# A change to a kernel

A Trainium2 kernel in raw Bass. Each change is traced through the code before it is run; then its result is given, and at the end why.

## The kernel

This version passes the check below. Parts that the changes do not touch are left out, as marked.

~~~python
import math
from collections import namedtuple
from contextlib import ExitStack
import concourse.bass as bass
from concourse import mybir
ALU = mybir.AluOpType
ACT = mybir.ActivationFunctionType
AX = mybir.AxisListType
F32 = mybir.dt.float32
F32R = mybir.dt.float32r
I32 = mybir.dt.int32
BF16 = mybir.dt.bfloat16
P = 128
BANK = 512
HALF = 64
# ... lines 16 to 24 left out
        self.slot, self.nth, self.uses = dict(slot_of), {}, {}
        for unit, slot in slot_of:
# ... lines 27 to 30 left out
        self.eng, self.sem, self.per, self.n = eng, sem, per_step, 0
    def step(self, at):
        self.at, self.n = at, 0
# ... lines 34 to 43 left out
def counter(b, g, steps, ahead=0):
# ... lines 45 to 50 left out
def f32(ap):
    return ap.bitcast(F32)
Engines = namedtuple("Engines", "sync gpsimd tensor scalar vector")
Place = namedtuple("Place", "bank filled nth_filled drained nth_drained free nth_free")
class Map:
    def __init__(self, nc, stage, at):
        self.nc, self.stage, self.at = nc, stage, at
    def __call__(self, name, shape, dt=F32):
        t = self.nc.alloc_sbuf_tensor_at(self.stage + "_" + name, shape, dt, offset=self.at)
        self.at = -(-(self.at + (2 if dt is BF16 else 4) * math.prod(shape[1:])) // 32) * 32
# ... lines 61 to 63 left out
def make_identity(pool, ident, made):
    pool.memset(ident[:, :], 0.0).then_inc(made, 1)
    pool.wait_ge(made, 1)
    pool.affine_select(out=ident[:, :], in_=ident[:, :], compare_op=ALU.not_equal, fill=1.0, base=0,
                       pattern=[[-1, P]], channel_multiplier=1).then_inc(made, 1)
def self_attention(nc, ctx, at, psum, shared, x, norm_w, Wq, Wkv, Wo, q_gamma, k_gamma, acc, x1, ff_weights, ff_sum, ff_mean, ff_scale):
    B, N, DM = x.shape
    H, D = q_gamma.shape
    HG = H // GROUPS
    NP = HG // 2
    GC = HG * D
    KC = DM // P
    R = N // 2
# ... lines 77 to 85 left out
    assert all(w.shape[1] == WN for w in ff_flat) and WN % B == 0
    assert GC == BANK and D == HALF and R <= P and NP == 4
    def steps(order):
        return [(name.rstrip("+"), name.count("+")) for name in order.split()]
    def sem(name):
        return ctx.enter_context(nc.semaphore("sa_" + name))
    bank = {"P0": psum["P0"], "P1": psum["P1"], "P2": psum["T"], "SA": psum["SA"][:, 0:BANK], "SB": psum["SA"][:, BANK:2 * BANK],
            "O0": psum["SB"][:, 0:BANK], "O1": psum["SB"][:, BANK:2 * BANK]}
# ... lines 94 to 99 left out
    ident, zero = shared
# ... lines 101 to 103 left out
    w_hi = [in_held(f"w_hi{i}", [P, KC, GC], F32R) for i in range(3)]
    w_lo = [in_held(f"w_lo{i}", [P, KC, GC], F32R) for i in range(3)]
    stage = in_early("stage", [P, 2, KC, GC])
    ff_in = in_early("ff_in", [P, NW, WC])
    xin = in_early("xin", [R, 2, DM])
    x_sq = in_early("x_sq", [R, 2, DM])
    sq = in_early("sq", [R, 4, DM])
    xt_hi = in_early("xt_hi", [P, KC, N], F32R)
    xt_lo = in_early("xt_lo", [P, KC, N], F32R)
    qs = in_early("qs", [R, 2, GC])
    ks = in_early("ks", [R, 2, GC])
    assert in_early.at <= at["late"]
# ... lines 116 to 119 left out
    q_hi = in_late("q_hi", [P, NP, N], F32R)
    q_lo = in_late("q_lo", [P, NP, N], F32R)
    k_hi = in_late("k_hi", [P, NP, N], F32R)
    k_lo = in_late("k_lo", [P, NP, N], F32R)
    v_hi = in_late("v_hi", [R, 2, NP, VP], F32R)
    v_lo = in_late("v_lo", [R, 2, NP, VP], F32R)
    w_hi.append(in_late("w_hi3", [P, KC, GC], F32R))
    w_lo.append(in_late("w_lo3", [P, KC, GC], F32R))
    o_hi = in_late("o_hi", [P, NP, N], F32R)
    o_lo = in_late("o_lo", [P, NP, N], F32R)
    in_late.at = max(in_late.at, at["rows"])
    y = in_late("y", [R, 2, DM])
    assert in_late.at <= at["rows_end"]
    res = in_late("res", [R, 2, DM])
    sums = in_late("sums", [P, 2, N])
# ... lines 135 to 137 left out
    wnorm = in_late("wnorm", [P, KC])
    gam = in_late("gam", [P, 2, H // 2])
    ss = in_late("ss", [R, 2])
    guard = in_late("guard", [R, 2])
    rq = in_late("rq", [R, 2, HN])
    stats = in_late("stats", [R, 2, 6])
    mv = in_late("mv", [R, 2, 2])
    rs = in_late("rs", [R, 2])
    assert in_late.at <= at["small"]
    UNITS = """XT0 XT1 Q0 K0 Q1 K1 V0 T0 V1 T1 T2 T3""".split()
    units = [(u, f"P{i % 3}") for i, u in enumerate(UNITS)]
    units += [(f"S{h}", ("SA", "SB")[h % 2]) for h in range(HG)]
# ... lines 150 to 155 stand in the diff
    def ps(u):
        return bank[slot[u]]
    filled = {s: sem(f"filled_{s}") for s in bank}
    drained = {s: sem(f"drained_{s}") for s in bank}
# ... lines 160 to 165 stand in the diff
    w_done = sem("w_done")
    x_in = sem("x_in")
    res_in = sem("res_in")
    ss_done = sem("ss_done")
    rows_done = sem("rows_done")
    xt_hi_done = sem("xt_hi_done")
    sq_done = sem("sq_done")
    reduced = [sem("reduced0"), sem("reduced1")]
    norm_own = [sem("norm_own0"), sem("norm_own1")]
    front_scaled = sem("front_scaled")
    v_hi_done = sem("v_hi_done")
# ... lines 177 to 195 left out
    LAST_USES = ["Q1", "K1", "V1"]
    assert [u for u in UNITS if u in LAST_USES] == LAST_USES
    def weights_after(order):
        return {name: i for i, name in enumerate([name for name, n in order if name in LAST_USES])}
# ... lines 200 to 210 left out
    def drained_count(u, at):
        return at(plan.uses[slot[u]], plan.nth[u] + 2)
    def free_count(u, at):
        return at(plan.uses[slot[u]], plan.nth[u] + 1)
    def step_before(u, at):
        return at(plan.uses[slot[u]], 1)
    def sync(sp):
        sp.dma_start(wnorm[:, :], norm_w.rearrange("(k p) -> p k", p=P), allow_slow_non_contiguous=True).then_inc(consts, 16)
        for t, gamma in enumerate((q_gamma, k_gamma)):
            sp.dma_start(gam[:, t, :], gamma.rearrange("(p t) d -> (t d) p", t=2),
                         allow_slow_non_contiguous=True).then_inc(consts, 16)
        def load_weights(g, which):
            c0 = g * GC
            blocks = [Wq[:, c0:c0 + GC], Wkv[:, c0:c0 + GC], Wkv[:, H * D + c0:H * D + c0 + GC], Wo[c0:c0 + GC, :]]
            for i in which:
# ... lines 226 to 228 left out
                sp.dma_start(stage[:, n % 2], blocks[i].rearrange("(k p) n -> p k n", p=P)).then_inc(w_in[n % 2], 16)
        def load_rows(src, before):
            if before:
                sp.wait_ge(filled[slot["XT1"]], filled_count("XT1", before))
                sp.wait_ge(ss_done, before(2, 2))
            sp.dma_start(xin[:, :, :], src.rearrange("(c r) n -> r c n", r=R)).then_inc(x_in, 16)
        def row(t, b):
            return t[bass.ds(b, 1)].rearrange("o s n -> (o s) n")
        def load_feed_forward(b, before):
            if before:
                sp.wait_ge(ff_added, before(NW, NW))
            for m in range(NW):
                sp.dma_start(ff_in[:, m, :], ff_flat[m][:, bass.ds(b * WC + (WC if before else 0), WC)]).then_inc(ff_loaded[m], 16)
# ... lines 242 to 249 left out
        def store(g, b):
# ... lines 251 to 253 left out
            else:
                sp.wait_ge(drained[slot["Y1"]], drained_count("Y1", at))
# ... lines 256 to 275 left out
    def gpsimd(pool):
        make_identity(pool, ident, made)
# ... lines 278 to 282 left out
        ORDER = steps("""P1 P2 P3 B0 P4 P5 P6 P7 B1 B2 B3 P0+""")
        def split_weights(h, at):
            pool.wait_ge(p_hi_done, at(HG, h + 1))
            pool.tensor_tensor(p_lo[:, h % NB, :], pr[:, h % NB, :], f32(p_hi[:, h % NB, :]), ALU.subtract).then_inc(p_split, 1)
        def split_output(p, at):
            pool.wait_ge(drained[slot[f"O{p}"]], drained_count(f"O{p}", at))
            if p == 0:
                pool.wait_ge(drained[slot["Y1"]], step_before("Y1", at))
            pool.tensor_tensor(o_hi[:, p, :], o32[:, p % 2, :], zero[:, 0:1].to_broadcast([P, N]), ALU.add).then_inc(o_hi_done, 1)
            pool.wait_ge(o_hi_done, at(NP, p + 1))
            pool.tensor_tensor(o_lo[:, p, :], o32[:, p % 2, :], f32(o_hi[:, p, :]), ALU.subtract).then_inc(o_split, 1)
# ... lines 294 to 298 left out
        def step(b, g):
            batches = batches_of(b, g)
            for name, n in ORDER:
                if batches[n]:
                    do(name, batches[n][1])
        for b in range(-AHEAD, 0):
            step(b, 0)
        for g in range(GROUPS):
            with pool.Fori(0, looped(g)) as b:
                step(b, g)
            for b in range(looped(g), B if g + 1 < GROUPS else B - 1):
                step(b, g)
        return lambda name: do(name, counter(B - 1, GROUPS - 1, B))
# ... lines 312 to 325 stand in the diff
                for t in range(2):
                    if slot[f"XT{t}"] != slot[u]:
                        pe.wait_ge(drained[slot[f"XT{t}"]], drained_count(f"XT{t}", at))
            pe.wait_ge(drained[slot[u]], free_count(u, at))
            passes = [(xs, ws, k) for k in range(KC) for xs, ws in ((xt_hi, w_hi), (xt_hi, w_lo), (xt_lo, w_hi))]
            for n, (xs, ws, k) in enumerate(passes):
                mm = pe.matmul(ps(u)[0:R, :], xs[:, k, c * R:c * R + R], ws[i][:, k, :],
                               start=(n == 0), stop=(n == len(passes) - 1))
            mm.then_inc(filled[slot[u]], 1)
        def transpose_qk(u, at):
            p = int(u[1])
            pe.wait_ge(drained[slot[u]], free_count(u, at))
            if p == 0:
                for s in ("Q0", "K0"):
                    pe.wait_ge(drained[slot[s]], drained_count(s, at))
                pe.wait_ge(front_scaled, at(2, 2))
            elif p == NP // 2:
                for s in ("Q1", "K1"):
                    pe.wait_ge(drained[slot[s]], drained_count(s, at))
            for i, t in enumerate((qs, ks)):
                for c in range(2):
                    mm = pe.transpose(ps(u)[:, i * N + c * R:i * N + c * R + R], t[:, c, p * P:p * P + P], ident[0:R, 0:R])
            mm.then_inc(filled[slot[u]], 1)
        def scores(p, at):
            heads = [f"S{2 * p + odd}" for odd in range(2)]
            for u in heads:
                pe.wait_ge(drained[slot[u]], free_count(u, at))
            pe.wait_ge(drained[slot[f"T{p}"]], drained_count(f"T{p}", at))
            products = ((k_hi, q_hi), (k_hi, q_lo), (k_lo, q_hi))
            for c in range(2):
                for n, (kt, qt) in enumerate(products):
                    for odd, u in enumerate(heads):
                        of = slice(HALF * odd, HALF * odd + HALF)
                        mm = pe.matmul(ps(u)[0:R, c * N:c * N + N], kt[of, p, c * R:c * R + R], qt[of, p, :],
                                       start=(n == 0), stop=(n == len(products) - 1))
                        if c == 1 and n == len(products) - 1:
                            mm.then_inc(filled[slot[u]], 1)
        def values(h, at):
            u = f"O{h // 2}"
            if h % 2 == 0:
                pe.wait_ge(drained[slot[u]], free_count(u, at))
            if h == 0:
                for s in {slot[t]: t for t in ("V0", "V1")}.values():
                    pe.wait_ge(drained[slot[s]], drained_count(s, at))
# ... lines 370 to 372 left out
            for n, (vs, pp, c) in enumerate(passes):
                mm = pe.matmul(ps(u)[:, (h % 2) * N:(h % 2) * N + N], vs[:, c, h // 2, at_v:at_v + P],
                               pp[:, h % NB, c * N:c * N + N], start=(n == 0), stop=(n == len(passes) - 1))
            if h % 2:
                mm.then_inc(filled[slot[u]], 1)
            else:
                mm.then_inc(even_done, 1)
        def project_out(c, at):
            u = f"Y{c}"
            pe.wait_ge(drained[slot[u]], free_count(u, at))
            passes = [(os, ws, p) for p in range(NP) for os, ws in ((o_hi, w_hi), (o_hi, w_lo), (o_lo, w_hi))]
            for n, (os, ws, p) in enumerate(passes):
                if c == 0 and n % 3 == 0:
                    pe.wait_ge(o_split, at(NP, p + 1))
# ... lines 387 to 398 stand in the diff
                project(name, at)
            elif name[0] == "S":
                scores(int(name[1]), at)
            elif name[0] == "O":
                values(int(name[1]), at)
            else:
                project_out(int(name[1]), at)
        def step(b, g):
            batches = batches_of(b, g)
            for name, n in ORDER:
                if batches[n]:
                    if name in WEIGHTS_FOR and isinstance(b, int) and (b + n) % B == 0:
                        pe.wait_ge(w_done, 4 * batches[n][0] + WEIGHTS_FOR[name])
                    elif name == "Y0":
# ... lines 413 to 421 left out
        def add_totals():
# ... lines 423 to 425 left out
            pe.matmul(bank["P2"][:, 0:NW], ones[:, :], ff_sum[:, :], start=True, stop=True).then_inc(ff_total, 1)
        def last(name):
            if name == "total":
                add_totals()
            else:
                if name == "Y0":
# ... lines 432 to 434 left out
    def scalar(act):
        def row_squares(at):
            act.wait_ge(x_in, at(16, 16))
            for c in range(2):
                act.activation(x_sq[:, c, :], xin[:, c, :], ACT.Square, accum_out=ss[:, c:c + 1]).then_inc(ss_done, 1)
        def head_squares(u, at):
            i, c = "QK".index(u[0]), int(u[1])
            act.wait_ge(filled[slot[u]], filled_count(u, at))
            act.activation(sq[:, 2 * c + i, :], ps(u)[0:R, :], ACT.Square).then_inc(sq_done, 1)
        def transposed_qk(g, u, at):
            p = int(u[1])
            act.wait_ge(filled[slot[u]], filled_count(u, at))
            act.activation(q_hi[:, p, :], ps(u)[:, 0:N], ACT.Copy).then_inc(t_hi_done, 1)
            act.activation(k_hi[:, p, :], ps(u)[:, N:2 * N], ACT.Copy, scale=gam[:, 1, g * NP + p:g * NP + p + 1]).then_inc(t_hi_done, 1)
        def clamp(h, at):
            u = f"S{h}"
            act.wait_ge(filled[slot[u]], filled_count(u, at))
            act.activation(th[:, h % NB, :], ps(u)[0:R, 0:2 * N], ACT.Tanh, scale=1.0 / SOFTCLAMP).then_inc(drained[slot[u]], 1)
        def exponentials(h, at):
            act.wait_ge(drained[slot[f"S{h}"]], drained_count(f"S{h}", at))
            act.activation(pr[:, h % NB, :], th[:, h % NB, :], ACT.Exp, scale=SOFTCLAMP * float(D) ** -0.5).then_inc(p_done, 1)
        def weights_hi(h, at):
            act.wait_ge(p_done, at(HG, h + 1))
            act.activation(p_hi[:, h % NB, :], pr[:, h % NB, :], ACT.Copy).then_inc(p_hi_done, 1)
        def weight_sums(p, at):
            u = f"O{p}"
            act.wait_ge(filled[slot[u]], filled_count(u, at))
            if p >= 2:
                act.wait_ge(drained[slot[f"O{p - 2}"]], drained_count(f"O{p - 2}", at))
            act.activation(sums[0:HALF, p % 2, :], ps(u)[HALF:P, 0:N], ACT.Copy).then_inc(sums_done, 1)
            act.activation(sums[HALF:P, p % 2, :], ps(u)[0:HALF, N:2 * N], ACT.Copy).then_inc(sums_done, 1)
        def split_weights(n):
            i = n % 4
            act.wait_ge(w_in[n % 2], 16 * (n // 2 + 1))
            if i == 0:
                act.wait_ge(consts, 16 * 3)
            for k in range(KC):
# ... lines 472 to 481 stand in the diff
            act.wait_ge(norm_own[0], at(LINKS, LINKS))
            act.activation(pair_view(v_hi, c), ps(u)[0:R, :].rearrange("r (p t d) -> r p t d", t=2, d=D),
                           ACT.Copy, scale=rq[:, 0, 2 * HG + c:2 * HG + c + 1]).then_inc(v_hi_done, 1)
        def add_magnitudes(m, b):
            act.wait_ge(ff_loaded[m], counter(b, 0, B)(16, 16))
            act.activation(ff_in[:, m, :], ff_in[:, m, :], ACT.Abs,
                           accum_out=ff_part[:, m, bass.ds(b, 1)]).then_inc(ff_added, 1)
        def load_residual(g, b, at):
            act.wait_ge(drained[slot["Y1"]], step_before("Y1", at))
            if g:
                act.wait_ge(stored, counter(b, 0, B)(16, 32))
# ... lines 493 to 499 stand in the diff
                row_squares(at)
            elif name[0] == "W":
                if g == 0:
                    add_magnitudes(int(name[1]), b)
            elif name == "L":
                load_residual(g, b, at)
            elif name[0] == "X":
                transposed_x(name, at)
            elif name[0] == "T":
                transposed_qk(g, name, at)
            elif name[0] in "QK":
# ... lines 511 to 513 left out
        def step(b, g):
            batches = batches_of(b, g)
            for name, n in ORDER:
                if batches[n]:
                    if isinstance(b, int) and g * B + b + n == 0:
                        if name == "Q0":
                            split_weights(0)
                            split_weights(1)
                        elif name == "Q1":
                            split_weights(2)
                        elif name == "T0":
                            act.wait_ge(gam_ready, 2)
                    do(name, batches[n][0], b, batches[n][1])
                    if name == "T3" and isinstance(b, int) and g * B + b + n == 0:
# ... lines 528 to 532 left out
        for g in range(GROUPS):
# ... lines 534 to 537 left out
            if g + 1 < GROUPS:
                act.wait_ge(filled[slot["Y1"]], counter(B - 1, g, B)(plan.uses[slot["Y1"]], plan.nth["Y1"] + 1))
                split_weights(4 * (g + 1) + 3)
        return lambda name: do(name, GROUPS - 1, B - 1, counter(B - 1, GROUPS - 1, B))
    def vector(dve):
        ROWS = slice(2 * HG, 2 * HG + 2)
# ... lines 544 to 547 left out
        def head_norms(u, at):
            i, c = "QK".index(u[0]), int(u[1])
            dve.wait_ge(sq_done, at(4, SQUARED.index(u) + 1))
            dve.tensor_reduce(ssq[:, c, i * HG:i * HG + HG], sq[:, 2 * c + i, :].rearrange("r (h d) -> r h d", d=D),
                              AX.X, ALU.add).then_inc(reduced[c], 1)
# ... lines 553 to 564 left out
        def scale_heads(u, at, heads=slice(0, HG)):
            i, c = "QK".index(u[0]), int(u[1])
            dve.wait_ge(norm_own[c], at(LINKS, LINKS))
            rows = ps(u)[0:R, :].rearrange("r (h d) -> r h d", d=D)[:, heads, :]
            factors = rq[:, c, i * HG:i * HG + HG][:, heads]
            return dve.tensor_tensor((qs, ks)[i][:, c, :].rearrange("r (h d) -> r h d", d=D)[:, heads, :], rows,
                                     factors.unsqueeze(2).to_broadcast([R, heads.stop - heads.start, D]), ALU.mult)
        def scale_some(name, at):
            u = name[:2]
            if name[2:] == "a":
                scale_heads(u, at, slice(0, HG // 2)).then_inc(front_scaled, 1)
            elif name[2:] == "b":
                scale_heads(u, at, slice(HG // 2, HG)).then_inc(drained[slot[u]], 1)
            else:
                scale_heads(u, at).then_inc(drained[slot[u]], 1)
        def transposed_qk(g, u, at):
            p = int(u[1])
            dve.wait_ge(t_hi_done, at(2 * NP, 2 * p + 2))
            dve.tensor_tensor(q_lo[:, p, :], ps(u)[:, 0:N], f32(q_hi[:, p, :]), ALU.subtract)
            dve.scalar_tensor_tensor(k_lo[:, p, :], ps(u)[:, N:2 * N], gam[:, 1, g * NP + p:g * NP + p + 1], f32(k_hi[:, p, :]),
                                     ALU.mult, ALU.subtract).then_inc(drained[slot[u]], 1)
        def invert_sums(p, at):
            dve.wait_ge(sums_done, at(2 * NP, 2 * p + 2))
            dve.reciprocal(sums[:, p % 2, :], sums[:, p % 2, :]).then_inc(inverted, 1)
        def normalise(p, at):
            u = f"O{p}"
            dve.wait_ge(inverted, at(NP, p + 1))
            if p >= 2:
                dve.wait_ge(o_split, at(NP, p - 1))
            dve.tensor_tensor(o32[0:HALF, p % 2, :], ps(u)[0:HALF, 0:N], sums[0:HALF, p % 2, :], ALU.mult)
            dve.tensor_tensor(o32[HALF:P, p % 2, :], ps(u)[HALF:P, N:2 * N], sums[HALF:P, p % 2, :],
                              ALU.mult).then_inc(drained[slot[u]], 1)
        def add_residual(c, at):
# ... lines 598 to 601 left out
            dve.wait_ge(filled[slot[u]], filled_count(u, at))
            dve.tensor_tensor(y[:, c, :], ps(u)[0:R, :], res[:, c, :], ALU.add).then_inc(drained[slot[u]], 1)
        def layernorm_link(link, b):
# ... lines 605 to 607 left out
            if link == 0:
                for c in range(2):
                    dve.wait_ge(drained[slot[f"Y{c}"]], drained_count(f"Y{c}", counter(b, 1, B)))
# ... lines 611 to 620 left out
            else:
                for c in range(2):
                    dve.tensor_scalar(y[:, c, :], y[:, c, :], mv[:, c, 0:1], rs[:, c:c + 1], ALU.subtract, ALU.mult).then_inc(y_done, 1)
        for used in drained.values():
            dve.sem_inc(used, 1)
        dve.sem_inc(stored, 16)
        dve.wait_ge(consts, 16 * 3)
        dve.tensor_scalar(gam[:, :, :], gam[:, :, :], 1.0, float(D) ** 0.5, ALU.add, ALU.mult).then_inc(gam_ready, 1)
        dve.wait_ge(gam_ready, 1)
        dve.tensor_tensor(gam[:, 1, :], gam[:, 0, :], gam[:, 1, :], ALU.mult).then_inc(gam_ready, 1)
        dve.wait_ge(gam_ready, 2)
        def weights_lo(n):
            i = n % 4
            for k in range(KC):
                dve.wait_ge(w_hi_done, KC * n + k + 1)
                scale = 1.0 if i == 3 else wnorm[:, k:k + 1]
                lo = dve.scalar_tensor_tensor(w_lo[i][:, k, :], stage[:, n % 2, k, :], scale, f32(w_hi[i][:, k, :]), ALU.mult, ALU.subtract)
            lo.then_inc(w_done, 1)
# ... lines 639 to 646 stand in the diff
            rows = ps(u)[0:R, :].rearrange("r (p t d) -> r p t d", t=2, d=D)
            for t in range(2):
                at_v = slice(2 * D * t, 2 * D * t + D)
                lo = dve.scalar_tensor_tensor(v_lo[:, c, :, at_v], rows[:, :, t, :], rq[:, 0, 2 * HG + c:2 * HG + c + 1],
                                              f32(v_hi[:, c, :, at_v]), ALU.mult, ALU.subtract)
# ... lines 652 to 658 stand in the diff
            if name == "G":
                mean_squares(at)
            elif name[0] == "F":
                if g:
                    layernorm_link(int(name[1:]), b)
            elif name[0] == "X":
                transposed_x(name, at)
            elif name[0] == "T":
                transposed_qk(g, name, at)
            elif name[0] == "H":
                head_norms(name[1:], at)
# ... lines 670 to 675 left out
        def step(b, g):
            batches = batches_of(b, g)
            for name, n in ORDER:
                if batches[n] and not (isinstance(b, int) and g * B + b + n == GROUPS * B - 1 and name[0] in "ID") and not (
                        isinstance(b, int) and g * B + b == GROUPS * B - 2 and name[0] == "F"):
                    if isinstance(b, int) and g * B + b + n == 0:
                        if name == "HQ0":
# ... lines 683 to 687 left out
                    if name == "T3" and isinstance(b, int) and g * B + b + n == 0:
                        weights_lo(3)
                    if name == "Y1" and last_of_group(b, g, n):
# ... lines 691 to 695 left out
        for g in range(GROUPS):
# ... lines 697 to 700 left out
            if g == 0:
                dve.wait_ge(ff_added, NW * B)
                dve.tensor_reduce(ff_sum[:, :], ff_part[:, :, :], AX.X, ALU.add).then_inc(ff_summed, 1)
        def mean_magnitudes():
            dve.wait_ge(ff_total, 1)
            dve.tensor_scalar(ff_mean[:, :], bank["P2"][:, 0:NW], 1.0 / (P * WN), 1e-5, ALU.mult, ALU.max).then_inc(ff_meaned, 1)
# ... lines 707 to 717 left out
    def filled_last(u):
        return filled[slot[u]], filled_count(u, at_end)
    def drained_last(s):
        return drained[s], at_end(plan.uses[s], plan.uses[s] + 1)
    def free_for(u):
        return {"CT00": [drained_last("P0"), drained_last("P1")], "S0.0": [drained_last(s) for s in ("SA", "SB", "O0", "O1")],
                "T0.0": [drained_last("P2"), (ff_meaned, 1)], "O0": [(y_done, 2 * B)]}.get(u, [])
    return Engines(sync, gpsimd, tensor, scalar, vector), free_for, filled_last("V1"), (w_done, 4 * GROUPS), (ff_scaled, 1)
def cross_attention(nc, ctx_mem, mem, psum, shared, sa_free, sa_projected, sa_stage_free, ff_scaled, x1, ctx, Wq, Wk, Wv, Wo, bo, acc, x2, ff_held, ff_weights, ff_ternary, ff_scale):
    B, N, DM = x1.shape
    _, S, CD = ctx.shape
    H = Wq.shape[1] // HALF
    D = HALF
    HG = H // GROUPS
    NP = HG // 2
    GC = HG * D
    KC, CC = DM // P, CD // P
    R = N // 2
    J = 126
# ... lines 737 to 739 left out
    JN = [J] * (JC - 2) + [JL, J]
    JH = JC // 2
    SH = S // 2 + 1
    S1 = S - SH
    SK = S // 2
    VH = HG // 2
    VC = VH * D
    assert GC == BANK and R <= P and SH <= BANK and JC == 6 and SH % 2 == 0 and S % 2 == 0 and HG == 8 and KC == 4 and CC == 3
# ... lines 748 to 754 left out
    PB = 3
    def steps(order):
        return [(name.rstrip("+"), name.endswith("+")) for name in order.split()]
    def sem(name):
        return ctx_mem.enter_context(nc.semaphore("ca_" + name))
    ident, zero = shared
# ... lines 761 to 770 left out
    xin = in_held("xin", [R, 2, DM])
    assert in_held.at == mem["held"] + sum(2 * t.shape[1] for t in ff_held) and WC <= 2 * GC
    xt = in_early("xt", [P, 2, KC, N], F32R)
    xt_hi, xt_lo = xt[:, 0], xt[:, 1]
# ... lines 775 to 793 left out
    in_late.at = mem["rows"]
# ... lines 795 to 801 left out
    in_late.at = max(in_late.at, mem["small"])
# ... lines 803 to 810 left out
    UNITS = """XT0 XT1 CT00 Q0 CT01 CT02 CT10 CT11 V00 V01 V02 Q1 Q2 CT12 K00 K01 K10 K11 K20 K21 V03 Q3 V04 V05 V10 K30 K31
# ... lines 812 to 836 left out
    def ps(u, at):
        return psum[slot_of(u, at)]
    filled = {s: sem("filled_" + s) for s in psum}
    drained = {s: sem("drained_" + s) for s in psum}
# ... lines 841 to 854 left out
    xt_hi_done = sem("xt_hi_done")
# ... lines 856 to 885 left out
    def in_loop(u, at):
        s = slot_of(u, at)
        return Place(psum[s], filled[s], filled_count(u, at), drained[s], drained_count(u, at), drained[s], free_count(u, at))
    def at_end(u, at):
        for s, units in END_UNITS.items():
            if u in units:
# ... lines 892 to 894 left out
                elif s == plans[-1].slot[u]:
                    free = drained[s], free_count(u, at)
# ... lines 897 to 907 left out
    def drained_count(u, at):
        s = slot_of(u, at)
        return at(plan_of(at).uses[s], plan_of(at).nth[u] + 2) + more_before(s, at)
    def free_count(u, at):
        s = slot_of(u, at)
        return at(plan_of(at).uses[s], plan_of(at).nth[u] + 1) + more_before(s, at)
# ... lines 914 to 928 left out
        first, step = (D, D) if lo else (0, 3 * D)
# ... lines 930 to 958 left out
    def sync(sp):
        def load_weights(g, first, last):
            c0 = g * GC
            blocks = [Wq[:, c0:c0 + GC], Wk[:, c0:c0 + GC], Wv[:, c0:c0 + GC], Wo[c0:c0 + GC, :]]
            for at, (i, k) in enumerate(CHUNKS[g][first:last], first):
                n = g * W + at
                if g and at in EARLY:
                    sp.dma_start(waiting(n), blocks[i][k * P:k * P + P, :]).then_inc(spare_in, 16)
# ... lines 967 to 969 left out
                sp.dma_start(stage[:, n % 2, :], blocks[i][k * P:k * P + P, :]).then_inc(w_in[n % 2], 16)
        def load_x(src, before):
            if before:
                sp.wait_ge(xt_hi_done, before(2, 2))
            sp.dma_start(xin[:, :, :], src.rearrange("(c r) n -> r c n", r=R)).then_inc(x_in, 16)
# ... lines 975 to 981 left out
        def keep_x(n, at):
            sp.wait_ge(drained[slot_of("XT1", at)], drained_count("XT1", at))
            sp.dma_start(xt_kept[n], f32(xt[:, :, :, :])).then_inc(xt_stored, 16)
        def keep_context(n, at):
            for a, keys in enumerate(HALVES):
                u = f"CT{a}2"
                sp.wait_ge(drained[slot_of(u, at)], drained_count(u, at))
# ... lines 989 to 1016 left out
        def rest(ff_first, ff_second, ff_third):
            first = at_front
            sp.sem_inc(stored, 16)
# ... lines 1020 to 1025 left out
            for g in range(GROUPS):
                for b in range(B):
# ... lines 1028 to 1037 left out
                    elif b == B - 1:
                        sp.wait_ge(ff_out, 16 * NW * WB * GROUPS)
                        for bank in ("P0", "P1"):
                            sp.wait_ge(drained[bank], uses_in_all(bank) + 1)
# ... lines 1042 to 1063 left out
                    if b == WB and g + 1 < GROUPS:
                        sp.wait_ge(xt_hi_done, 2 * B)
# ... lines 1066 to 1076 left out
    def gpsimd(pool):
# ... lines 1078 to 1081 left out
        def split_output(p, at, place):
# ... lines 1083 to 1085 left out
            pool.wait_ge(o_summed, at(NP, p + 1))
            pool.tensor_tensor(o_hi[:, p, :], o32[:, p % 2, :], zero[:, 0:1].to_broadcast([P, N]), ALU.add).then_inc(o_hi_done, 1)
            pool.wait_ge(o_hi_done, at(NP, p + 1))
            pool.tensor_tensor(o_lo[:, p, :], o32[:, p % 2, :], f32(o_hi[:, p, :]), ALU.subtract).then_inc(o_split, 1)
        ORDER = steps("""B0 N4.1 N5.1 FR0 B1 FC0 N6.0 N7.0 FT0 N6.1 N7.1 FR1 B2 FC1 N0.0+ N1.0+ FT1 N0.1+ N1.1+ FR2 B3 FC2 KX N2.0+ N3.0+ FT2 N2.1+ N3.1+ N4.0+ N5.0+ KC""")
        def round_weights(m, at):
            pool.wait_ge(ff_in, at(16 * NW, 16 * (m + 1)))
            pool.sem_inc(ff_turns, 1)
            pool.tensor_scalar(ff_chunk, ff_chunk, ff_scale[:, m:m + 1], ROUND, ALU.mult, ALU.add).then_inc(ff_rounded, 1)
        def clip_weights(m, at):
            pool.wait_ge(ff_rounded, at(NW, m + 1))
            pool.sem_inc(ff_turns, 1)
            pool.tensor_scalar(ff_chunk, ff_chunk, ROUND - 1.0, ROUND + 1.0, ALU.max, ALU.min).then_inc(ff_clipped, 1)
        def ternary_weights(m, at):
            pool.wait_ge(ff_clipped, at(NW, m + 1))
            pool.sem_inc(ff_turns, 1)
            pool.tensor_scalar(ff_small, ff_chunk, -ROUND, None, ALU.add).then_inc(ff_done, 1)
        def load_kept_x(n, before):
            pool.wait_ge(xt_stored, 16 * B)
            pool.wait_ge(filled[slot_of("Q3", before)], filled_count("Q3", before))
            pool.dma_start(xt[:, :, :, :], xt_kept[n].rearrange("o p t k n -> (o p) t k n")).then_inc(kept_x_in, 16)
        def load_kept_context(n, before):
            for a in range(2):
                pool.wait_ge(ct_stored[a], 16 * B)
            for u in ("K31", "V15"):
                pool.wait_ge(filled[slot_of(u, before)], filled_count(u, before))
            for keys, loaded in zip((slice(0, JH * J), slice(JH * J, S)), kept_ctx_in):
                pool.dma_start(ct[:, :, :, keys], ct_kept[n, :, :, :, keys].rearrange("o p t k n -> (o p) t k n")).then_inc(loaded, 16)
        def do(name, at, place=in_loop):
# ... lines 1115 to 1118 left out
        def step(at, ahead, chunk=None, kept=None):
# ... lines 1120 to 1145 left out
    def tensor(pe):
        def passes(chunks, a_hi, a_lo, b_hi, b_lo):
            return [(k, a, b) for k in range(chunks) for a, b in ((a_hi, b_hi), (a_hi, b_lo), (a_lo, b_hi))]
        def after_split(source, u, at):
            if slot_of(source, at) != slot_of(u, at):
                pe.wait_ge(drained[slot_of(source, at)], drained_count(source, at))
        def transpose_x(u, at):
            t = int(u[2])
            pe.wait_ge(x_in, at(16, 16))
            for k in (2 * t, 2 * t + 1):
                for c in range(2):
                    col = (k % 2) * N + c * R
                    mm = pe.transpose(ps(u, at)[:, col:col + R], xin[:, c, k * P:k * P + P], ident[0:R, 0:R])
            return mm
        def kept_in(source, at):
            pe.wait_ge(kept_x_in if source == "x" else kept_ctx_in[source], at(16, 16) - 16 * B)
        def transpose_context(u, at):
# ... lines 1163 to 1167 left out
            for j in range(JH):
                n = JL if JH * a + j == JC - 1 else J
                mm = pe.transpose(ps(u, at)[:, j * J:j * J + n], ctx_in[0:n, JH * a + j, k * P:k * P + P], ident[0:n, 0:n])
            return mm
        def project_q(u, at):
# ... lines 1173 to 1178 left out
            for n, (k, ws, xs) in enumerate(todo):
                mm = pe.matmul(ps(u, at)[:, 0:N], ws[:, k, p * P:p * P + P], xs[:, k, :], start=(n == 0), stop=(n == len(todo) - 1))
            return mm
        def project_k(u, at):
# ... lines 1183 to 1188 left out
            for n, (k, ws, cs) in enumerate(todo):
                mm = pe.matmul(ps(u, at)[:, 0:SH], ws[:, k, p * P:p * P + P], cs[:, k, a * S1:a * S1 + SH],
                               start=(n == 0), stop=(n == len(todo) - 1))
            return mm
        def project_v(u, at):
# ... lines 1194 to 1199 left out
            for n, (k, cs, ws) in enumerate(todo):
                mm = pe.matmul(ps(u, at)[0:J, 0:VC], cs[:, k, J0[j]:J0[j] + J], ws[:, k, vh * VC:vh * VC + VC],
# ... lines 1202 to 1204 left out
        def unit(u, at):
            pe.wait_ge(drained[slot_of(u, at)], free_count(u, at))
            kinds[u[0]](u, at).then_inc(filled[slot_of(u, at)], 1)
        def scores(p, c, at):
# ... lines 1209 to 1215 left out
            for half in range(2):
                for n, (qs, ks) in enumerate(products):
                    for odd, u in enumerate(heads):
                        of = slice(HALF * odd, HALF * odd + HALF)
                        mm = pe.matmul(ps(u, at)[0:R, BANK * half:BANK * half + SH], qs[of, p, c * R:c * R + R],
# ... lines 1221 to 1223 left out
        def transpose_weights(h, t, at, place):
            to = place(f"T{h}.{t}", at)
# ... lines 1226 to 1228 left out
            for n, (j, c) in enumerate(BLOCKS[t]):
                mm = pe.transpose(to.bank[0:J, n * R:n * R + R], pr[:, h % PB, c, J0[j]:J0[j] + J], ident[0:R, 0:R])
            mm.then_inc(to.filled, 1)
        def values(h, at, place):
            to, source = place(f"O{h}", at), [place(f"T{h}.{t}", at) for t in range(3)]
# ... lines 1234 to 1240 left out
            for j in range(JC):
                mm = pe.matmul(to.bank[:, 0:2 * N], v_st[0:JN[j], j, h, :], big[0:JN[j], h % 2, j, :, :].rearrange("s l n -> s (l n)"),
                               start=(j == 0), stop=(j == JC - 1))
            mm.then_inc(to.filled, 1)
        def project_out(c, at, place):
            to = place(f"Y{c}", at)
            pe.wait_ge(to.free, to.nth_free)
            todo = passes(NP, o_hi, o_lo, w_hi[3], w_lo[3])
            for n, (p, os, ws) in enumerate(todo):
                if c == 0 and n % 3 == 0:
                    pe.wait_ge(o_split, at(NP, p + 1))
                mm = pe.matmul(to.bank[0:R, 0:DM], os[:, p, c * R:c * R + R], ws[:, p, :], start=(n == 0), stop=(n == len(todo) - 1))
            mm.then_inc(to.filled, 1)
        ORDER = steps("""XT0+ XT1+ S2.1 T3.0 CT00+ Q0+ T3.1 CT01+ O2 T3.2 CT02+ CT10+ S3.0 T4.0 CT11+ O3 T4.1 V00+ V01+ T4.2 S3.1 V02+
# ... lines 1255 to 1257 left out
        def do(name, at, place=in_loop):
# ... lines 1259 to 1268 left out
        def step(g, at, ahead, weights=0):
# ... lines 1270 to 1298 left out
    def scalar(act):
# ... lines 1300 to 1347 left out
        def lower_values(h, at, place):
            source = place(f"O{h}", at)
            act.wait_ge(source.filled, source.nth_filled)
            to, p = HALF * (h % 2), h // 2
# ... lines 1352 to 1354 left out
        ORDER = steps("""XT0+ XT1+ T3.0 CT00+ S4.1 Q0+ T3.1 CT01+ S5.1 O2 T3.2 CT02+ CT10+ T4.0 CT11+ S6.0 O3 T4.1 S7.0 V00+ V01+ T4.2
# ... lines 1356 to 1358 left out
        def do(name, at, place=in_loop):
# ... lines 1360 to 1397 left out
    def vector(dve):
# ... lines 1399 to 1493 left out
        ORDER = steps("""XT0+ XT1+ M4.1 T3.0 CT00+ M5.1 Q0+ T3.1 CT01+ R4.1 R5.1 O2 T3.2 CT02+ CT10+ M6.0 T4.0 CT11+ M7.0 O3 T4.1 R6.0
# ... lines 1495 to 1498 left out
        def do(name, at, g=None, b=None, place=in_loop):
# ... lines 1500 to 1580 left out
def feed_forward(nc, ctx, at, psum, ident, ca_free, held, x2, F, wt, wmean, out):
    M, DM = x2.shape
    KC, FC, FB = DM // P, F // P, F // BANK
    T = M // P
    OC = DM // P
    assert M % P == 0 and DM == BANK and FB == 4 and KC == 4
    def sem(name):
        return ctx.enter_context(nc.semaphore("ff_" + name))
# ... lines 1589 to 1594 left out
    xin = in_early("xin", [P, DM])
# ... lines 1596 to 1702 left out
    def tensor(pe):
        pe.sem_inc(y_filled, 1)
        def transpose_x(t):
            pe.wait_ge(xq_done, t + 2)
            pe.wait_ge(xqt_done, t)
            for k in range(KC):
                mm = pe.transpose(xt_ps[:, k * P:k * P + P], xq[:, k * P:k * P + P], ident_b[:, :])
            mm.then_inc(xt_filled, 1)
        def gate_up(t, first, blocks):
            if blocks[0] == 0:
                pe.wait_ge(xqt_done, t + 1)
            for f in blocks:
                for m, (done, used) in enumerate(((gate_filled, sg_done), (up_filled, h_done))):
                    if not first or f >= 2:
                        pe.wait_ge(used, FB * t + f - 1)
                    for k in range(KC):
                        mm = pe.matmul(gu_ps[(2 * f + m) % 4][:, :], xqt[:, k, :], wt[m][:, k * F + f * BANK:k * F + f * BANK + BANK],
                                       start=(k == 0), stop=(k == KC - 1))
                    mm.then_inc(done, 1)
        def transpose_h(t, first, blocks):
            for q in blocks:
# ... lines 1724 to 1727 left out
                for j in range(4 * q, 4 * q + 4):
                    mm = pe.transpose(ht_ps[q % 2][:, (j % 4) * P:(j % 4) * P + P], hq[:, j * P:j * P + P], ident_b[:, :])
                mm.then_inc(ht_filled, 1)
        def down(t, ahead=None):
            pe.wait_ge(y_summed, t + 1)
            for k in range(FC):
# ... lines 1734 to 1737 left out
                mm = pe.matmul(y_ps[:, :], hqt[:, k, :], wt[2][:, k * DM:k * DM + DM], start=(k == 0), stop=(k == FC - 1))
# ... lines 1739 to 1750 left out
        def tile(t, first=False, ahead=True):
# ... lines 1752 to 1815 left out
    def vector(dve):
        for used in (xq_done, y_summed):
            dve.sem_inc(used, 1)
        X = 5
        LN = 4
        H = 2 + 2
# ... lines 1822 to 1836 left out
        def hidden(t, f, first=False):
# ... lines 1838 to 1956 left out
def layers(nc, base, held, x, ctx_768, norm_w, Wq, Wkv, Wo, q_gamma, k_gamma, xWq, xWk, xWv, xWo, bo, acc1, x1, acc2, x2, weights,
           ternary, total, mean, scale, out):
    EARLY = 66208
    with ExitStack() as ctx:
# ... lines 1961 to 1967 left out
        psum = {s: ctx.enter_context(nc.psum_tensor(f"att_ps_{s}", [P, 2 * BANK], F32)) for s in ("SA", "SB")}
        psum.update({s: ctx.enter_context(nc.psum_tensor(f"att_ps_{s}", [P, BANK], F32)) for s in ("T", "O", "P0", "P1")})
# ... lines 1970 to 2033 left out
def decoder_layer(nc, x, ctx_768, norm_w, Wq, Wkv, Wo, q_gamma, k_gamma, xWq, xWk, xWv, xWo, bo, w_gate, w_up, w_down, out):
    def rows(name):
# ... lines 2036 to 2070 left out
~~~

## The check

Each version is built for the chip and then run in the instruction-level simulator with its race detector on. The run must end, and the outputs must be finite and agree with the reference within bounds. A version can fail by a data race, a semaphore race, a deadlock, NaN or inf, wrong values, a read of memory that it has not written, or a refusal by the build. The simulator fills memory that was never written with NaN and refuses most reads of bytes that still belong to an earlier tile.

## Change 1, to the kernel above

~~~diff
--- before.py
+++ after.py
@@ -150,6 +150,14 @@
     units += [(u, f"O{i % 2}") for i, u in enumerate([f"O{p}" for p in range(NP)] + ["Y0", "Y1"])]
     plan = Banks(units)
     slot = plan.slot
+    X_ROWS = {"XT0": slice(0, HALF), "XT1": slice(HALF, R)}
+    def x_columns(t, u):
+        rows = X_ROWS[u]
+        v = t[:, :, :]
+        return bass.AP(t, v.offset + rows.start, [v.ap[0], (R, 2 * KC), (1, rows.stop - rows.start)])
+    def x_blocks(u):
+        width = X_ROWS[u].stop - X_ROWS[u].start
+        return ps(u)[:, 0:2 * KC * width].rearrange("p (k n) -> p k n", n=width)
     def pair_view(t, c):
         v = t[:, c, :, :]
         return bass.AP(t, v.offset, [v.ap[0], (VP, NP), (2 * D, 2), (1, D)])
@@ -160,6 +168,7 @@
     made = sem("made")
     consts = sem("consts")
     gam_ready = sem("gam_ready")
+    x_begun = sem("x_begun")
     pads = sem("pads")
     w_in = [sem("w_in0"), sem("w_in1")]
     w_hi_done = sem("w_hi_done")
@@ -312,14 +321,17 @@
     def tensor(pe):
         pe.wait_ge(made, 2)
         pe.wait_ge(pads, 2)
-        def transpose_x(u, at):
+        def transpose_x(at):
             pe.wait_ge(x_in, at(16, 16))
-            pe.wait_ge(drained[slot[u]], free_count(u, at))
-            for kk in range(2):
-                for c in range(2):
-                    k = 2 * int(u[2]) + kk
-                    mm = pe.transpose(ps(u)[:, kk * N + c * R:kk * N + c * R + R], xin[:, c, k * P:k * P + P], ident[0:R, 0:R])
-            mm.then_inc(filled[slot[u]], 1)
+            for u in X_ROWS:
+                pe.wait_ge(drained[slot[u]], free_count(u, at))
+            pe.sem_inc(x_begun, 1)
+            for n, (k, c) in enumerate((k, c) for k in range(KC) for c in range(2)):
+                for u, rows in X_ROWS.items():
+                    width = rows.stop - rows.start
+                    mm = pe.transpose(ps(u)[:, n * width:n * width + width], xin[rows, c, k * P:k * P + P], ident[rows, rows])
+                    if n == 2 * KC - 1:
+                        mm.then_inc(filled[slot[u]], 1)
         def project(u, at):
             i, c = "QKV".index(u[0]), int(u[1])
             if u == PROJECTED[0]:
@@ -387,12 +399,12 @@
                 mm = pe.matmul(ps(u)[0:R, :], os[:, p, c * R:c * R + R], ws[3][:, p, :],
                                start=(n == 0), stop=(n == len(passes) - 1))
             mm.then_inc(filled[slot[u]], 1)
-        ORDER = steps("""S1 O0 O1 S2 Q0+ O2 O3 K0+ S3 O4 O5 Q1+ O6 O7 K1+ V0+ Y0 T0+ V1+ S0+ T1+ T2+ Y1 XT0++ T3+ XT1++""")
+        ORDER = steps("""S1 O0 O1 S2 Q0+ O2 O3 K0+ S3 O4 O5 Q1+ O6 O7 K1+ V0+ Y0 T0+ V1+ S0+ T1+ T2+ Y1 T3+ X++""")
         PROJECTED = [u for u in UNITS if u[0] != "X"]
         WEIGHTS_FOR = {next(u for u in PROJECTED if u[0] == kind): i + 1 for i, kind in enumerate("QKV")}
         def do(name, at):
-            if name[0] == "X":
-                transpose_x(name, at)
+            if name == "X":
+                transpose_x(at)
             elif name[0] == "T":
                 transpose_qk(name, at)
             elif name[0] in "QKV":
@@ -472,10 +484,8 @@
                 scale = 1.0 if i == 3 else wnorm[:, k:k + 1]
                 act.activation(w_hi[i][:, k, :], stage[:, n % 2, k, :], ACT.Copy, scale=scale).then_inc(w_hi_done, 1)
         def transposed_x(u, at):
-            t = int(u[2])
             act.wait_ge(filled[slot[u]], filled_count(u, at))
-            act.activation(xt_hi[:, 2 * t:2 * t + 2, :], ps(u)[:, 0:2 * N].rearrange("p (k n) -> p k n", k=2),
-                           ACT.Copy).then_inc(xt_hi_done, 1)
+            act.activation(x_columns(xt_hi, u), x_blocks(u), ACT.Copy).then_inc(xt_hi_done, 1)
         def values_hi(c, at):
             u = f"V{c}"
             act.wait_ge(filled[slot[u]], filled_count(u, at))
@@ -493,7 +503,7 @@
             src = acc if g else x
             act.dma_start(res[:, :, :], src[b].rearrange("(c r) n -> r c n", r=R)).then_inc(res_in, 16)
         ORDER = steps("""A2 A3 E2 E3 P2 B0 A4 P3 W0 Q0+ E4 A5 P4 E5 W1 B1 P5 K0+ A6 A7 E6 E7 P6 B2 P7 W2 Q1+ B3 L K1+ V0+ T0+ X++ V1+
-                   A0+ A1+ T1+ T2+ E0+ P0+ E1+ P1+ XT0++ T3+ XT1++""")
+                   A0+ A1+ T1+ T2+ E0+ P0+ E1+ P1+ T3+ XT0++ XT1++""")
         WEIGHTS_AFTER = weights_after(ORDER)
         def do(name, g, b, at):
             if name == "X":
@@ -639,8 +649,7 @@
         def transposed_x(u, at):
             t = int(u[2])
             dve.wait_ge(xt_hi_done, at(2, t + 1))
-            dve.tensor_tensor(xt_lo[:, 2 * t:2 * t + 2, :], ps(u)[:, 0:2 * N].rearrange("p (k n) -> p k n", k=2),
-                              f32(xt_hi[:, 2 * t:2 * t + 2, :]), ALU.subtract).then_inc(drained[slot[u]], 1)
+            dve.tensor_tensor(x_columns(xt_lo, u), x_blocks(u), f32(x_columns(xt_hi, u)), ALU.subtract).then_inc(drained[slot[u]], 1)
         def values_lo(c, at):
             u = f"V{c}"
             dve.wait_ge(v_hi_done, at(2, c + 1))
@@ -652,7 +661,7 @@
             lo.then_inc(drained[slot[u]], 1)
         ORDER = steps("""HK0+ D1 N0.0+ N0.1+ N0.2+ N0.3+ N0.4+ N0.5+ N0.6+ N0.7+ N0.8+ N0.9+ N0.10+ I2 N0.11+ Q0+ K0+ D2 I3 HQ1+ D3
                    HK1+ N1.0+ N1.1+ N1.2+ N1.3+ N1.4+ N1.5+ N1.6+ N1.7+ N1.8+ N1.9+ N1.10+ N1.11+ Q1a+ K1a+ Q1b+ K1b+ T0+ V0+ Y0
-                   V1+ T1+ T2+ G++ Y1 F0 XT0++ XT1++ T3+ F1 F2 F3 F4 F5 F6 F7 F8 F9 F10 I0+ D0+ F11 F12 HQ0++ F13 F14 I1+""")
+                   V1+ T1+ T2+ G++ Y1 F0 T3+ XT0++ XT1++ F1 F2 F3 F4 F5 F6 F7 F8 F9 F10 I0+ D0+ F11 F12 HQ0++ F13 F14 I1+""")
         WEIGHTS_AFTER = {"T0": 0, "V0": 1, "V1": 2}
         SQUARED = ["Q0", "K0", "Q1", "K1"]
         def do(name, g, b, at):
~~~

### Trace

1. Hunks in order.
 - Units: adds `X_ROWS`, `x_columns` and `x_blocks`, which are views of `xt_hi`/`xt_lo` and of the XT bank.
 - Semaphores: adds `x_begun`.
 - PE `transpose_x`: one call fills XT0 and XT1 together, split by rows of `xin` instead of by `k`.
 - PE ORDER: `XT0++ T3+ XT1++` becomes `T3+ X++`; `do` dispatches "X".
 - ACT `transposed_x`: writes `x_columns(xt_hi, u)`.
 - ACT ORDER: T3 moves before XT0.
 - DVE `transposed_x`: uses the new views.
 - DVE ORDER: T3 moves before XT0 and XT1.

2. Layout. `xt_hi` is `[P, KC, N]` with `R = N // 2`, so element (k, c, r) sits at `k*N + c*R + r = R*(2k+c) + r`. `x_columns` starts at `rows.start` and walks `(R, 2*KC)` then `(1, width)`. The PE enumerates `(k, c)` with k outer, so n = 2k+c, and it writes block n at `n*width`. `x_blocks` reads the blocks as `(k n)` with `n=width`.
 - First trip: n=0 gives k=0, c=0, and column `rows.start`.
 - Middle trip: n=3 gives k=1, c=1, and column 3R = N+R.
 - Last trip: n=7 gives k=3, c=1, and column 7R = 3N+R.
 Each pair of blocks agrees with what `project` reads at `xs[:, k, c * R:c * R + R]`. XT0 covers rows 0..63 and XT1 rows 64..R-1, which together cover every column.

3. Space in the bank and R. `xt` rows were formerly drained as two k blocks per unit, `2t:2t+2` for t in 0,1, so KC = 4. XT0 fills 8*64 = 512 fp32, which is exactly one 2 KiB bank. XT1 fills 8*(R-64), at most 512, since the assert gives `R <= P`. N is not printed; R must exceed 64 for XT1 to be non-empty. Four R-wide `q`/`k` blocks in a T unit fit in 512 with R = 128, which agrees with this. No printed line sets R at or below 64.

4. Are the operands of the transposes legal? For XT1 the input is `xin[64:R, c, k*P:k*P+P]` and the identity is `ident[64:R, 64:R]`; both start at partition 64. That diagonal block is itself an identity, because `make_identity` puts 1.0 where row equals column. The output is 128 partitions by width columns, from partition 0. The Trainium skill's tensor-engine page allows row tiles at 0/32/64/96, provided the tile position follows the operands' start partitions. `scores` already multiplies with `of = slice(64, 128)` operands.

5. Can the two row tiles collide in PSUM? The Trainium skill's PSUM page says that different row tiles may not access one bank at the same time. Slots follow `P{i % 3}`: XT0 P0, XT1 P1, Q0 P2, K0 P0, Q1 P1, K1 P2, V0 P0, T0 P1, V1 P2, T1 P0, T2 P1, T3 P2. All row-0 transposes go to P0 and all row-64 ones to P1. These are separate `[P, BANK]` tensors, one bank each. Interleaving the two therefore never puts two row tiles into one bank. The full-height transpose before them, T3, writes P2.

6. Does a flag in one bank spoil the other? A clear of written bits is per bank, and no group here accumulates: each block is written once. Earlier blocks keep their data when a later one clears bits. The old code likewise put four transposes in a bank.

7. PE waits. `pe.wait_ge(drained[slot[u]], free_count(u, at))` runs for P0 and P1. The previous user of P0 is T1 and of P1 is T2; DVE drains both at `T1+ T2+`, before anything it does for X. `x_in` is still awaited. The fill increments sit on n = 7 for each unit, XT0 just ahead of XT1. ACT can then begin on P0 while the last XT1 transpose writes P1; the banks are disjoint.

8. Reuse of `xin`. `load_rows` waits `filled[slot["XT1"]]` and `ss_done`. All XT0 transposes are issued before XT1's last one. The Trainium skill's tensor-engine page says matmuls start and end in program order, row tiles included, so XT1's increment covers XT0's reads.

9. Reuse of `xt_hi`/`xt_lo`. ACT overwrites `xt_hi` after `filled` of XT0. On the PE, X comes after V1, the last projection, so that fill implies the earlier reads finished. Could ACT's XT0 touch columns that a projection still needs? All projections of the previous batch precede X on the PE queue, so no. DVE writes `xt_lo` after `xt_hi_done` at t+1, with ACT running XT0 then XT1, which keeps the counts 1 and 2 meaningful.

10. Next batch's reads. `Q0` is the first of PROJECTED and is in P2, so neither XT slot equals it: both `drained` waits are issued, and each is incremented by DVE's subtract. Every projection reads both row halves of `xt_hi` through both units, and both are awaited here before Q0.

11. Moved T3. Is there a cycle?
 - On the PE, T3 needs V1 drained in P2; DVE does V1 before T1.
 - ACT T3 needs T3 filled, and DVE T3 needs `t_hi_done`.
 - PE X then needs T1 and T2 drained, both before T3 on DVE.
 - ACT XT0/XT1 need X filled, and DVE needs ACT.
 DVE's Y1 ahead of T3 waits for a PE fill that is before T3 in the PE order. All three engines list T3, XT0, XT1 alike.

12. Prologue and hooks. At b=-2 only the `++` entry X runs, for batch 0, with banks freed by the initial `sem_inc` on every `drained`. At b=-1, T3 of batch 0 comes first, followed by the weight-3 split on ACT (its lines partly left out) and `weights_lo(3)` on DVE, then XT of batch 1. Could the sync queue hold weight 3 behind a row load waiting for XT1? That fill needs only PE, `x_in` and T1/T2 drained, none of which follows the weight split. No loop forms. The last batch has no X ahead.

13. P2 and `qs`/`ks`. DVE still passes T3 before the next batch's scaling overwrites `qs`/`ks`, and its T3 wait follows ACT's read of the filled bank, so the PE's reads are over. `q_hi[:, 3]` was last read by `S3`, earlier on the PE than T3.

14. `x_begun` is incremented only by the PE, and no printed line waits on it, so no count depends on it. It gives no ordering, and none is drawn from it. The number of semaphores in use cannot be totalled from the printed lines; the growth is one.

15. Engine operands. ACT reads P0/P1 and writes F32R SBUF through a 3-dim pattern whose partition dim is `v.ap[0]`, with later steps R and 1 inside the row: the last column is 7R + R - 1 = 4N - 1. DVE takes one PSUM input and one SBUF input. Both are legal.

16. Weighing. The riskiest access is the pair of concurrent row-tile transposes; the slot assignment P0/P1 closes it. The second is the reload of `xin`, closed by the `filled` XT1 wait with ordered matmul completion. The remaining doubt lies in the left-out lines and R. The forecast is a pass.

Verdict before the run: it passes the check (chance of passing: 86 in 100).

### Result

The version passed the check. It also gave the right result on a Trainium2 chip.

## Why change 1 passed

A near version failed with a data race:

~~~text
PsumBankConflict: PSUM bank conflict (core 0): PE WRITE(att_ps_P1) and the earlier PE WRITE(att_ps_P1) both use PSUM bank 7, partitions 0-31, and nothing orders them: the earlier instruction is PE instruction #8 and engine PE is only synchronized with PE instructions through #0. PSUM collision: two Tensor Engine matmuls from different row tiles (stationary operands at SBUF partitions 64 and 0, tiling mode 64x128) write the same PSUM bank quadrant (partitions 0-127 and 0-127) without ordering. The PE array runs different row tiles of one tiling mode concurrently; on trn2 this is NRT error 1004 (PSUM_COLLISION) at 4 or more fp32 columns per matmul and silently wrong sums at 1-2 columns.
[cut]
~~~

From that version to this one (the hunks that bear on the fault; 3 others are left out):

~~~diff
--- before.py
+++ after.py
@@ -151,4 +151,12 @@
     plan = Banks(units)
     slot = plan.slot
+    X_ROWS = {"XT0": slice(0, HALF), "XT1": slice(HALF, R)}
+    def x_columns(t, u):
+        rows = X_ROWS[u]
+        v = t[:, :, :]
+        return bass.AP(t, v.offset + rows.start, [v.ap[0], (R, 2 * KC), (1, rows.stop - rows.start)])
+    def x_blocks(u):
+        width = X_ROWS[u].stop - X_ROWS[u].start
+        return ps(u)[:, 0:2 * KC * width].rearrange("p (k n) -> p k n", n=width)
     def pair_view(t, c):
         v = t[:, c, :, :]
@@ -313,27 +322,15 @@
         pe.wait_ge(made, 2)
         pe.wait_ge(pads, 2)
-        TOP, REST = slice(0, HALF), slice(HALF, R)
-        def transpose_rows(to, rows):
-            bank, tile, first = to
-            return pe.transpose(bank[:, first + rows.start:first + rows.stop], tile[rows], ident[rows, rows])
-        def transpose_two(units, blocks):
-            assert slot[units[0]] != slot[units[1]]
-            for a, b in zip(*blocks):
-                transpose_rows(a, TOP)
-                transpose_rows(b, REST)
-            for a, b in zip(*blocks):
-                second = transpose_rows(b, TOP)
-                first = transpose_rows(a, REST)
-            second.then_inc(filled[slot[units[1]]], 1)
-            first.then_inc(filled[slot[units[0]]], 1)
-        def x_blocks(u):
-            t = int(u[2])
-            return [(ps(u), xin[:, c, k * P:k * P + P], (k % 2) * N + c * R) for k in (2 * t, 2 * t + 1) for c in range(2)]
         def transpose_x(at):
             pe.wait_ge(x_in, at(16, 16))
-            units = ("XT0", "XT1")
-            for u in units:
+            for u in X_ROWS:
                 pe.wait_ge(drained[slot[u]], free_count(u, at))
-            transpose_two(units, [x_blocks(u) for u in units])
+            pe.sem_inc(x_begun, 1)
+            for n, (k, c) in enumerate((k, c) for k in range(KC) for c in range(2)):
+                for u, rows in X_ROWS.items():
+                    width = rows.stop - rows.start
+                    mm = pe.transpose(ps(u)[:, n * width:n * width + width], xin[rows, c, k * P:k * P + P], ident[rows, rows])
+                    if n == 2 * KC - 1:
+                        mm.then_inc(filled[slot[u]], 1)
         def project(u, at):
             i, c = "QKV".index(u[0]), int(u[1])
@@ -348,27 +345,18 @@
                                start=(n == 0), stop=(n == len(passes) - 1))
             mm.then_inc(filled[slot[u]], 1)
-        def front_ready(at):
-            for s in ("Q0", "K0"):
-                pe.wait_ge(drained[slot[s]], drained_count(s, at))
-            pe.wait_ge(front_scaled, at(2, 2))
-        def back_ready(at):
-            for s in ("Q1", "K1"):
-                pe.wait_ge(drained[slot[s]], drained_count(s, at))
-        def qk_blocks(u):
+        def transpose_qk(u, at):
             p = int(u[1])
-            return [(ps(u), t[:, c, p * P:p * P + P], i * N + c * R) for i, t in enumerate((qs, ks)) for c in range(2)]
-        def transpose_qk(u, at):
             pe.wait_ge(drained[slot[u]], free_count(u, at))
-            if u == "T0":
-                front_ready(at)
-            for bank, tile, first in qk_blocks(u):
-                mm = pe.transpose(bank[:, first:first + R], tile, ident[0:R, 0:R])
+            if p == 0:
+                for s in ("Q0", "K0"):
+                    pe.wait_ge(drained[slot[s]], drained_count(s, at))
+                pe.wait_ge(front_scaled, at(2, 2))
+            elif p == NP // 2:
+                for s in ("Q1", "K1"):
+                    pe.wait_ge(drained[slot[s]], drained_count(s, at))
+            for i, t in enumerate((qs, ks)):
+                for c in range(2):
+                    mm = pe.transpose(ps(u)[:, i * N + c * R:i * N + c * R + R], t[:, c, p * P:p * P + P], ident[0:R, 0:R])
             mm.then_inc(filled[slot[u]], 1)
-        def transpose_middle(at):
-            units = ("T1", "T2")
-            for u in units:
-                pe.wait_ge(drained[slot[u]], free_count(u, at))
-            back_ready(at)
-            transpose_two(units, [qk_blocks(u) for u in units])
         def scores(p, at):
             heads = [f"S{2 * p + odd}" for odd in range(2)]
@@ -499,8 +485,6 @@
                 act.activation(w_hi[i][:, k, :], stage[:, n % 2, k, :], ACT.Copy, scale=scale).then_inc(w_hi_done, 1)
         def transposed_x(u, at):
-            t = int(u[2])
             act.wait_ge(filled[slot[u]], filled_count(u, at))
-            act.activation(xt_hi[:, 2 * t:2 * t + 2, :], ps(u)[:, 0:2 * N].rearrange("p (k n) -> p k n", k=2),
-                           ACT.Copy).then_inc(xt_hi_done, 1)
+            act.activation(x_columns(xt_hi, u), x_blocks(u), ACT.Copy).then_inc(xt_hi_done, 1)
         def values_hi(c, at):
             u = f"V{c}"
@@ -666,6 +650,5 @@
             t = int(u[2])
             dve.wait_ge(xt_hi_done, at(2, t + 1))
-            dve.tensor_tensor(xt_lo[:, 2 * t:2 * t + 2, :], ps(u)[:, 0:2 * N].rearrange("p (k n) -> p k n", k=2),
-                              f32(xt_hi[:, 2 * t:2 * t + 2, :]), ALU.subtract).then_inc(drained[slot[u]], 1)
+            dve.tensor_tensor(x_columns(xt_lo, u), x_blocks(u), f32(x_columns(xt_hi, u)), ALU.subtract).then_inc(drained[slot[u]], 1)
         def values_lo(c, at):
             u = f"V{c}"
~~~

The riskiest place is the pair of row-tile transposes that the PE may run at once: `xin[rows, c, k * P:k * P + P]` starts at partition 0 for XT0 and 64 for XT1. The Trainium skill's PSUM page and the message give the rule: different row tiles of one tiling mode must not write one bank quadrant unordered.

The line that keeps it is `mm = pe.transpose(ps(u)[:, n * width:n * width + width], ...)`. A unit is now a row half, so every row-0 tile goes to XT0 in P0 and every row-64 tile to XT1 in P1. The drains follow through `x_columns` and `x_blocks`.

In the near version a unit held two `k` blocks of all R rows, so each bank took both halves. `transpose_two` alternated banks inside each loop, but its first loop sent `transpose_rows(b, REST)` to P1 and its second sent `transpose_rows(b, TOP)` there, with no wait between.

The message reports this: two PE writes of `att_ps_P1`, stationary operands at partitions 64 and 0. The pair is likely XT1's, the earlier being PE instruction #8. `transpose_middle` fed T1 and T2 to the same helper; that call is gone too.

The near version on a chip: not run. The message gives error 1004 or wrong sums there.

The trace in hindsight. The forecast was right. Step 5 decided it: it worked out `P{i % 3}` and found row-0 tiles only in P0 and row-64 tiles only in P1, the separation the near version lacked. Step 2's block order and step 10's two drain waits close the layout and reader risks.

Step 12 is false as worded: "At b=-2 only the `++` entry X runs". That holds on the PE; ACT also has `XT0++ XT1++`, and DVE has `G++`, `XT0++`, `XT1++` and `HQ0++`. Its conclusion stands.

Step 3's R above 64 is inferred, and step 12 leans on partly left-out prologue lines. The pass settles for this run the doubts on R, semaphore space and the prologue; the separate chip run gave the right result.

To carry over. When a full-height transpose is split into row tiles at partitions 0 and 64, list the PSUM bank of each tile and check that no bank quadrant receives both row tiles of one tiling mode without a wait or an explicit drain between them. Alternating banks inside one loop does not cover a later loop that swaps them.
